# A change to a kernel

A Trainium2 kernel in raw Bass. Each change is traced through the code before it is run; then its result is given, and at the end why.

## The inputs

From the reference program:

~~~python
kernel_name = 'mk_metaformer_d2_conv_nchw128_0a6681'
~~~

The reference program's inputs, by name, type and shape:

~~~text
x: float32 [2, 128, 64, 64]
L0_conv_b1_offw: float32 [2, 128, 1, 1]
L0_conv_b1_offb: float32 [2]
L0_conv_b1_modw: float32 [1, 128, 1, 1]
L0_conv_b1_modb: float32 [1]
L0_conv_b1_regw: float32 [256, 128, 1, 1]
L0_conv_b1_gng: float32 [256]
L0_conv_b1_gnb: float32 [256]
L0_conv_b2_offw: float32 [2, 128, 1, 1]
L0_conv_b2_offb: float32 [2]
L0_conv_b2_modw: float32 [1, 128, 1, 1]
L0_conv_b2_modb: float32 [1]
L0_conv_b2_regw: float32 [256, 128, 1, 1]
L0_conv_b2_gng: float32 [256]
L0_conv_b2_gnb: float32 [256]
L0_conv_b3_offw: float32 [18, 128, 3, 3]
L0_conv_b3_offb: float32 [18]
L0_conv_b3_modw: float32 [9, 128, 3, 3]
L0_conv_b3_modb: float32 [9]
L0_conv_b3_regw: float32 [256, 128, 3, 3]
L0_conv_b3_gng: float32 [256]
L0_conv_b3_gnb: float32 [256]
L0_conv_b4_offw: float32 [98, 128, 7, 7]
L0_conv_b4_offb: float32 [98]
L0_conv_b4_modw: float32 [49, 128, 7, 7]
L0_conv_b4_modb: float32 [49]
L0_conv_b4_regw: float32 [256, 128, 7, 7]
L0_conv_b4_gng: float32 [256]
L0_conv_b4_gnb: float32 [256]
L0_conv_pool_w: float32 [256, 128, 1, 1]
L0_conv_pool_gng: float32 [256]
L0_conv_pool_gnb: float32 [256]
L0_conv_fuse_w: float32 [128, 1280, 1, 1]
L0_conv_fuse_gng: float32 [128]
L0_conv_fuse_gnb: float32 [128]
L0_ffn_router_w: float32 [128, 8]
L0_ffn_router_b: float32 [8]
L0_ffn_expert_w: float32 [8, 128, 128]
L0_ffn_expert_b: float32 [8, 128]
L1_conv_in_proj_w: float32 [512, 128]
L1_conv_dwconv_w: float32 [512, 1, 5, 5]
L1_conv_conv1d_w: float32 [256, 1, 4]
L1_conv_conv1d_b: float32 [256]
L1_conv_x_proj_w: float32 [40, 256]
L1_conv_dt_proj_w: float32 [256, 8]
L1_conv_dt_proj_b: float32 [256]
L1_conv_A_log: float32 [256, 16]
L1_conv_D: float32 [256]
L1_conv_out_proj_w: float32 [128, 256]
L1_conv_ca_fc1_w: float32 [16, 256]
L1_conv_ca_fc2_w: float32 [256, 16]
L1_conv_sa_conv_w: float32 [1, 2, 7]
L1_ffn_gate_w: float32 [64, 128]
L1_ffn_gate_b: float32 [64]
L1_ffn_weight1: float32 [64, 129, 512]
L1_ffn_weight2: float32 [64, 513, 128]
~~~

## The kernel

This version passes the check below. Parts that the changes do not touch are left out, as marked.

~~~python
from contextlib import ExitStack
import numpy as np
import concourse.bass as bass
from concourse import mybir
ALU = mybir.AluOpType
ACT = mybir.ActivationFunctionType
F32 = mybir.dt.float32
I32 = mybir.dt.int32
AX_X = mybir.AxisListType.X
P = 128
B = 2
H = W = 64
L = H * W
N = B * L
TILE = 128
TILES = N // TILE
TPG = 4
GROUPS = TILES // TPG
GPB = GROUPS // B
SPAN = TPG * TILE
O = 256
HALVES = O // P
BRANCHES = [("b4", 7), ("b3", 3), ("b1", 1), ("b2", 1)]
TAPS_OF = [k * k for _, k in BRANCHES]
TAPS = sum(TAPS_OF)
FIRST_TAP = [sum(TAPS_OF[:i]) for i in range(len(BRANCHES))]
# ... lines 27 to 33 left out
class Tally:
    def __init__(self, eng, sem, base=0):
        self.eng, self.sem, self.base, self.n = eng, sem, base, 0
    def done(self, ins):
        ins.then_inc(self.sem, 1)
        self.n += 1
    def settle(self):
        self.eng.wait_ge(self.sem, self.base + self.n)
# ... lines 42 to 49 left out
    def sb(name, shape, dt=F32):
        return ctx.enter_context(nc.sbuf_tensor(f"{tag}_{name}", shape, dt))
    def pb(name, shape, dt=F32):
        return ctx.enter_context(nc.psum_tensor(f"{tag}_{name}", shape, dt))
    def sem(name):
        held.append(nc.alloc_semaphore(f"{tag}_{name}"))
        return held[-1]
# ... lines 57 to 59 left out
        _, _, sem = tools(nc, ctx, "id")
# ... lines 61 to 71 left out
        _, _, sem = tools(nc, ctx, tag)
        cleared = sem("cleared")
# ... lines 74 to 78 left out
def layer_norm(nc, tag, ident, x_dram, tok_sb, eps, chan_at=None):
    with ExitStack() as ctx:
        sb, pb, sem = tools(nc, ctx, tag)
# ... lines 82 to 91 left out
        loaded = [sem(f"loaded{s}") for s in range(2)]
        turned = sem("turned")
# ... lines 94 to 101 left out
        steps = sem("steps")
        PER = 3 * TPG + 1
# ... lines 104 to 118 left out
            def turn(g, s):
                pe.wait_ge(loaded[s], (g + 2 - s) * 8)
                pe.wait_ge(tok_free, g + 1)
                for j in range(TPG):
                    last = nc.tensor.transpose(tok_ps[s][:, j, :], x_in[s][:, j * TILE:(j + 1) * TILE], ident[:])
                last.then_inc(turned, 1)
# ... lines 125 to 214 left out
        sb, _, sem = tools(nc, ctx, "ct")
        zeros = sb("zeros", [QSIDE, 2 * P])
        cleared = sem("cleared")
# ... lines 218 to 251 left out
        sb, _, sem = tools(nc, ctx, "ks")
# ... lines 253 to 271 left out
SLOTS = 4
def deformable(nc, ident, table, strips, offset_w, offset_b, base_pos, row_base, tap_w, y_dram, stats_sb):
# ... lines 274 to 283 left out
    LAST_TAP = [t0 + taps - 1 for t0, taps in zip(FIRST_TAP, TAPS_OF)]
    VT = TPG - 1
    with ExitStack() as ctx:
        sb, pb, sem = tools(nc, ctx, "df")
        w_sb = sb("w", [P, TAPS, O])
        corners = [sb(f"corners{s}", [P, TPG, 4, P]) for s in range(SLOTS)]
        rows = [sb(f"rows{s}", [P, TPG], I32) for s in range(SLOTS)]
# ... lines 291 to 295 left out
        weight_sb = sb("weight", [P, 2, TAPS, TPG, 4])
# ... lines 297 to 299 left out
        base_sb = sb("base", [P, 2, TAPS])
        row_sb = sb("row", [P, TILES + TPG])
        first_sb = sb("first", [P, GROUPS + 1])
# ... lines 303 to 313 left out
        turn_ps = [pb(f"turn_ps{s}", [P, SPAN]) for s in range(2)]
        acc_ps = [pb(f"acc_ps{s}", [P, HALVES, SPAN]) for s in range(2)]
        conv_ps = [pb(f"conv_ps{s}", [P, 512]) for s in range(2)]
        cleared = sem("cleared")
        loaded = sem("loaded")
# ... lines 319 to 327 left out
        steps = sem("steps")
# ... lines 329 to 338 left out
        turned = sem("turned")
# ... lines 340 to 345 left out
        stored = [sem(f"stored{br}") for br in range(len(BRANCHES))]
# ... lines 347 to 349 left out
        def group_loop(eng, unit, after=lambda g, ring, tap: None):
# ... lines 351 to 408 left out
        def _(dve):
# ... lines 410 to 505 left out
            PER_POSITION, PER_INDEX, PER_FACTOR = 6, 5, 4
            PER = PER_POSITION + PER_INDEX + PER_FACTOR + 4
# ... lines 508 to 526 left out
        def _(pe):
            pe.sem_inc(turned, 2)
            pe.sem_inc(multiplied, 2)
            def convolve(c, tile, part, parts):
                s, done = tile % 2, c * TPG + tile
                share = -(-len(conv_taps) // parts)
                if part == 0:
                    if tile % 2 == 0:
                        pe.wait_ge(patched, KMAX * (2 * c + tile // 2 + 1))
                    if not isinstance(done, int) or done >= 2:
                        pe.wait_ge(sorted_out, (done - 1) * SORTS)
                    nc.tensor.matmul(conv_ps[s][:, 0:COLS], ones[:], bias_sb[:], start=True, stop=False)
                for ky, kx in conv_taps[part * share:(part + 1) * share]:
                    middle = (ky, kx) == (HALO, HALO)
                    inner = 2 <= ky <= 4 and 2 <= kx <= 4
                    n = COLS if middle else c1 if inner else c3
                    row = ky + 2 * (tile % 2)
                    m = nc.tensor.matmul(conv_ps[s][:, 0:n], patch[:, kx, row * W:(row + 2) * W],
                                         ow_sb[:, ky, kx, 0:n], start=False, stop=middle,
                                         skip_group_check=not middle)
                    if middle:
                        m.then_inc(convolved, 1)
            def unit(g, tap):
                n, pair = g * TAPS + tap, tap % 2
                br = max(i for i, t0 in enumerate(FIRST_TAP) if t0 <= tap)
                first, last = tap == FIRST_TAP[br], tap == LAST_TAP[br]
# ... lines 553 to 674 left out
COLS_GN = B * SLOTS_IN * HALVES
def group_moments(nc, tag, average, mean, var, gamma, beta, scale, shift, cols, eps):
    with ExitStack() as ctx:
        sb, pb, sem = tools(nc, ctx, tag)
# ... lines 679 to 686 left out
        steps = sem("steps")
# ... lines 688 to 702 left out
        def _(dve):
# ... lines 704 to 714 left out
            nc.vector.tensor_tensor(gvar[:], gvar[:], ps[2][:, 0:cols], ALU.add).then_inc(spread, 1)
# ... lines 716 to 724 left out
def fuse(nc, d, y_dram, stats_sb, mean_sb, x_dram, out_dram):
    with ExitStack() as ctx:
        sb, pb, sem = tools(nc, ctx, "fu")
# ... lines 728 to 737 left out
        scale = sb("scale", [P, COLS_GN])
# ... lines 739 to 746 left out
        pooled = sb("pooled", [P, B * HALVES])
# ... lines 748 to 750 left out
        with ExitStack() as c2:
# ... lines 752 to 754 left out
            loaded = sem2("loaded")
            steps = sem2("steps")
# ... lines 757 to 791 left out
        with ExitStack() as c2:
# ... lines 793 to 819 left out
            def _(act):
                for b in range(B):
                    for h in range(HALVES):
                        c, n = column(b, SLOTS_IN - 1, h), b * HALVES + h
                        nc.scalar.activation(pooled[:, n:n + 1], mean[:, c:c + 1], ACT.Relu, bias=shift[:, c:c + 1],
                                             scale=scale[:, c:c + 1]).then_inc(pool_ready, 1)
                act.wait_ge(part, 1)
                nc.scalar.activation(pooled_part[:], part_ps[:, 0:B], ACT.Copy).then_inc(part_kept, 1)
# ... lines 828 to 860 left out
            def _(dve):
# ... lines 862 to 865 left out
                dve.wait_ge(counted, GROUPS)
                for b in range(B):
                    nc.vector.bn_aggr(mv[:], stats_f[:, b * GPB:(b + 1) * GPB, :].rearrange("p g k -> p (g k)"))\
                        .then_inc(counted, 1)
                    dve.wait_ge(counted, GROUPS + 3 * b + 1)
                    nc.vector.tensor_copy(mean_f[:, b:b + 1], mv[:, 0:1]).then_inc(counted, 1)
                    nc.vector.tensor_copy(var_f[:, b:b + 1], mv[:, 1:2]).then_inc(counted, 1)
                    dve.wait_ge(counted, GROUPS + 3 * b + 3)
        group_moments(nc, "gf", average_f, mean_f, var_f, gamma_f, beta_f, scale_f, shift_f, B, EPS_GN)
        with ExitStack() as c2:
# ... lines 876 to 880 left out
            stored = sem2("stored")
# ... lines 882 to 884 left out
            def _(sp):
                for q, (b, px) in enumerate(parts):
                    sp.dma_start(x_in[q][:], x_dram[b, :, px]).then_inc(x_loaded[q], 16)
                for q, (b, px) in enumerate(parts):
                    sp.wait_ge(added, q + 1)
                    sp.dma_start(out_dram[b, :, px], x_in[q][:]).then_inc(stored, 16)
                sp.wait_ge(stored, 16 * len(parts))
            @block.scalar
            def _(act):
                for q, (b, px) in enumerate(parts):
                    f = fused[:, q * (L // 2):(q + 1) * (L // 2)]
                    nc.scalar.activation(f, f, ACT.Relu, bias=shift_f[:, b:b + 1],
                                         scale=scale_f[:, b:b + 1]).then_inc(active, 1)
            @block.vector
            def _(dve):
                for q in range(len(parts)):
                    dve.wait_ge(active, q + 1)
                    dve.wait_ge(x_loaded[q], 16)
                    nc.vector.tensor_tensor(x_in[q][:], x_in[q][:], fused[:, q * (L // 2):(q + 1) * (L // 2)],
                                            ALU.add).then_inc(added, 1)
# ... lines 905 to 909 left out
        sb, _, _ = tools(nc, ctx, "l0")
# ... lines 911 to 929 left out
def mixture(nc, d, ident, x_dram, norm_sb, out_dram):
    E = EXPERTS
    with ExitStack() as ctx:
        sb, pb, sem = tools(nc, ctx, "mx")
# ... lines 934 to 948 left out
        at = sb("at", [P, TPG, 2])
# ... lines 950 to 961 left out
        loaded = sem("loaded")
# ... lines 963 to 979 left out
        stored = [sem(f"stored{s}") for s in range(2)]
        steps = sem("steps")
        PER = 13 + 4 * TPG
        block = ctx.enter_context(nc.Block())
        @block.sync
        def _(sp):
# ... lines 986 to 990 left out
            def turn_over(b, gl, s, ahead):
                sp.wait_ge(out_added, b * GPB + gl + 1)
                sp.dma_start(out_dram[b, :, bass.ds(gl * SPAN, SPAN)], x_in[s][:]).then_inc(stored[s], 16)
                sp.wait_ge(stored[s], (b * GPB + gl + 2 - s) * 8)
# ... lines 995 to 1004 left out
        def _(pool):
            def stage(g, s):
                nc.gpsimd.tensor_copy(xn[s][:], norm_sb[:, bass.ds(g * SPAN, SPAN)]).then_inc(xn_ready, 1)
# ... lines 1008 to 1017 left out
        def _(pe):
# ... lines 1019 to 1050 left out
            def turn_out(g):
                pe.wait_ge(mixed_done, g + 1)
                for j in range(TPG):
                    m = nc.tensor.transpose(out_ps[:, j * TILE:(j + 1) * TILE], summed[:, j, :], ident[:])
                m.then_inc(out_turned, 1)
            route(0, 0)
            with pe.Fori(0, GROUPS // 2 - 1) as i:
# ... lines 1058 to 1063 left out
            rest(GROUPS - 2, 0)
            route(GROUPS - 1, 1)
            turn_out(GROUPS - 2)
            rest(GROUPS - 1, 1)
            turn_out(GROUPS - 1)
        @block.scalar
        def _(act):
            with act.Fori(0, GROUPS) as g:
# ... lines 1072 to 1074 left out
                nc.scalar.activation(gate_t[:], gate_ps[0:E, :], ACT.Copy).then_inc(gate_kept, 1)
        @block.vector
        def _(dve):
# ... lines 1078 to 1084 left out
            with dve.Fori(0, GROUPS // 2) as i:
                for s in range(2):
                    g = 2 * i + s
                    own = Tally(dve, steps, g * PER)
                    logits = route_ps[:, 0:TPG * E].rearrange("p (j e) -> p j e", e=E)
                    dve.wait_ge(routed, g + 1)
                    own.done(v.tensor_reduce(peak[:], logits, AX_X, ALU.max))
# ... lines 1092 to 1097 left out
                    own.done(v.tensor_reduce(total[:], ez[:], AX_X, ALU.add))
# ... lines 1099 to 1101 left out
                    own.done(v.tensor_tensor(prob[:], ez[:], every(total[:]), ALU.mult))
# ... lines 1103 to 1109 left out
                        own.done(v.max_index(top_at[:, j, :], top[:, j, :], prob[:, j, :]))
                    own.settle()
                    own.done(v.tensor_copy(at[:], top_at[:, :, 0:2]))
                    own.done(v.tensor_reduce(peak[:], top[:, :, 0:2], AX_X, ALU.add))
                    own.settle()
                    own.done(v.reciprocal(peak[:], peak[:]))
                    own.settle()
                    own.done(v.tensor_tensor(share[:], top[:, :, 0:2],
                                             peak[:].unsqueeze(2).broadcast_to([P, TPG, 2]), ALU.mult))
                    numbers = number[:].unsqueeze(1).broadcast_to([P, TPG, E])
                    own.done(v.tensor_tensor(gate[:], numbers, every(at[:, :, 0]), ALU.is_equal))
                    own.done(v.tensor_tensor(pick[:], numbers, every(at[:, :, 1]), ALU.is_equal))
                    own.settle()
                    own.done(v.tensor_tensor(gate[:], gate[:], every(share[:, :, 0]), ALU.mult))
                    own.done(v.tensor_tensor(pick[:], pick[:], every(share[:, :, 1]), ALU.mult))
                    own.settle()
                    v.tensor_tensor(gate[:], gate[:], pick[:], ALU.add).then_inc(gated, 1)
                    dve.wait_ge(gated, g + 1)
                    for j in range(TPG):
                        dve.wait_ge(experted, g * TPG + j + 1)
                        own.done(v.tensor_tensor(product[:], expert_ps[j % 2][:],
                                                 gate[:, j, :].unsqueeze(2).broadcast_to([P, E, P]), ALU.mult))
                        own.settle()
                        dve.sem_inc(expert_free, 1)
                        own.done(v.tensor_reduce(mixed[:, j, :], product[:].rearrange("p e c -> p c e"), AX_X,
                                                 ALU.add))
                        own.settle()
                    dve.wait_ge(biased, g + 1)
                    v.tensor_tensor(summed[:], mixed[:], bias_ps[:], ALU.add).then_inc(mixed_done, 1)
                    dve.wait_ge(out_turned, g + 1)
                    dve.wait_ge(x_loaded[s], (i + 1) * 16)
                    v.tensor_tensor(x_in[s][:], x_in[s][:], out_ps[:], ALU.add).then_inc(out_added, 1)
                    dve.wait_ge(out_added, g + 1)
                    assert own.n == PER, own.n
def layer0_ffn(nc, d, ident, x1, x2):
    with ExitStack() as ctx:
        sb, _, _ = tools(nc, ctx, "l0f")
        norm_sb = sb("norm", [P, N])
        tok_sb = sb("tok", [P, TILES, P])
        layer_norm(nc, "ln1", ident, x1, tok_sb, 1e-5,
                   lambda b, g: norm_sb[:, bass.ds((b * GPB + g) * SPAN, SPAN)])
        mixture(nc, d, ident, x1, norm_sb, x2)
    sweep(nc)
DI = 2 * P
ZX = 2 * DI // P
DWK = 5
DWH = DWK // 2
DWP = H + 2 * DWH
STATES = 16
# ... lines 1159 to 1178 stand in the diff
        loaded = sem("loaded")
        cleared = sem("cleared")
# ... lines 1181 to 1320 stand in the diff
        sb, pb, sem = tools(nc, ctx, "at")
        fc1 = sb("fc1", [P, HALVES, RED])
        fc2 = sb("fc2", [RED, DI])
        conv1_w = sb("conv1_w", [P, HALVES, CONV1])
        spatial_w = sb("spatial_w", [TILES, 2 * SPATIAL])
        pooled = sb("pooled", [P, HALVES, 2, B])
        hidden = sb("hidden", [RED, 2, B])
        both = sb("both", [RED, B])
        channel = sb("channel", [P, HALVES, B])
        zmean = sb("zmean", [P, TILES])
        zmax = sb("zmax", [P, TILES])
        rows = sb("rows", [TILES, 2, P])
        zeros = sb("zeros", [2 * B, SPATIAL // 2])
        window = sb("window", [TILES, 2, P + SPATIAL - 1])
        acc = sb("acc", [TILES, P])
        gate = sb("gate", [TILES, P])
        ps = [pb(f"ps{i}", [P, 512]) for i in range(5)]
        loaded = sem("loaded")
        steps = sem("steps")
        pool_done = sem("pool_done")
        product = sem("product")
        hidden_done = sem("hidden_done")
        both_done = sem("both_done")
        channel_done = sem("channel_done")
        zready = sem("zready")
        zturned = sem("zturned")
        rows_done = sem("rows_done")
        written = sem("written")
        windowed = sem("windowed")
        summed = sem("summed")
        gate_done = sem("gate_done")
        block = ctx.enter_context(nc.Block())
        half = SPATIAL // 2
        @block.sync
        def _(sp):
            for dst, src in ((fc1, d["fc1"]), (fc2, d["fc2"]), (conv1_w, d["conv1_w"]),
                             (spatial_w, d["spatial_w"].partition_broadcast(TILES))):
                sp.dma_start(dst[:], src).then_inc(loaded, 16)
            sp.wait_ge(zready, 3)
            sides = zs_dram.rearrange("k b n -> (k b) n")
            sp.dma_start(sides[:, 0:half], zeros[:]).then_inc(written, 16)
            sp.dma_start(sides[:, half + L:], zeros[:]).then_inc(written, 16)
            sp.wait_ge(rows_done, 2)
            for k in range(2):
                for b in range(B):
                    t0 = b * (TILES // B)
                    sp.dma_start(zs_dram[k, b, half:half + L].rearrange("(t p) -> t p", p=P),
                                 rows[t0:t0 + TILES // B, k, :]).then_inc(written, 16)
            sp.wait_ge(written, 16 * (2 + 2 * B))
            for k in range(2):
                for b in range(B):
                    t0 = b * (TILES // B)
                    at = zs_dram[k, b]
                    src = bass.AP(tensor=at.tensor, offset=at.offset, ap=[[P, TILES // B], [1, P + SPATIAL - 1]])
                    sp.dma_start(window[t0:t0 + TILES // B, k, :], src).then_inc(windowed, 16)
# ... lines 1376 to 1379 left out
        def _(pe):
            pe.wait_ge(zready, 3)
            nc.tensor.transpose(ps[2][0:TILES, 0:P], zmean[:], ident[:]).then_inc(zturned, 1)
            nc.tensor.transpose(ps[3][0:TILES, 0:P], zmax[:], ident[:]).then_inc(zturned, 1)
            pe.wait_ge(loaded, 16 * 4)
            pe.wait_ge(pool_done, 1)
            for h in range(HALVES):
                m = nc.tensor.matmul(ps[0][0:RED, 0:2 * B], fc1[:, h, :], pooled[:, h].rearrange("p k b -> p (k b)"),
# ... lines 1388 to 1390 left out
            for h in range(HALVES):
                m = nc.tensor.matmul(ps[1][:, h * B:(h + 1) * B], fc2[:, h * P:(h + 1) * P], both[:],
# ... lines 1393 to 1395 left out
        def _(act):
            act.wait_ge(zturned, 2)
            for k in range(2):
                nc.scalar.activation(rows[:, k, :], ps[2 + k][0:TILES, 0:P], ACT.Copy).then_inc(rows_done, 1)
# ... lines 1400 to 1408 left out
        def _(dve):
            v = nc.vector
            own = Tally(dve, steps)
            v.memset(zeros[:], 0.0).then_inc(zready, 1)
            own.done(v.tensor_tensor(zmean[:], ztotal_sb[:, 0, :], ztotal_sb[:, 1, :], ALU.add))
            own.settle()
            v.tensor_scalar(zmean[:], zmean[:], 1.0 / DI, None, ALU.mult).then_inc(zready, 1)
            v.tensor_tensor(zmax[:], zpeak_sb[:, 0, :], zpeak_sb[:, 1, :], ALU.max).then_inc(zready, 1)
            for h in range(HALVES):
                own.done(v.tensor_reduce(pooled[:, h, 0, :], total_sb[:, h], AX_X, ALU.add))
                own.done(v.tensor_reduce(pooled[:, h, 1, :], peak_sb[:, h], AX_X, ALU.max))
            own.settle()
            v.tensor_scalar(pooled[:, :, 0, :], pooled[:, :, 0, :], 1.0 / L, None, ALU.mult).then_inc(pool_done, 1)
            dve.wait_ge(hidden_done, 1)
            v.tensor_tensor(both[:], hidden[:, 0, :], hidden[:, 1, :], ALU.add).then_inc(both_done, 1)
            dve.wait_ge(channel_done, 1)
            dve.wait_ge(loaded, 16 * 4)
            for h in range(HALVES):
                for b in range(B):
                    own.done(v.tensor_scalar(conv1_sb[:, h, b, :], conv1_w[:, h, :], channel[:, h, b:b + 1], None,
                                             ALU.mult))
            dve.wait_ge(windowed, 16 * 2 * B)
            for n in range(2 * SPATIAL):
                k, tap = n // SPATIAL, n % SPATIAL
                src = window[:, k, tap:tap + P]
                if n == 0:
                    v.tensor_scalar(acc[:], src, spatial_w[:, 0:1], None, ALU.mult).then_inc(summed, 1)
                else:
                    dve.wait_ge(summed, n)
                    v.scalar_tensor_tensor(out=acc[:], in0=src, scalar=spatial_w[:, n:n + 1], in1=acc[:],
                                           op0=ALU.mult, op1=ALU.add).then_inc(summed, 1)
            own.settle()
def causal(nc, tag, d, b, u_dram, conv1_sb, xs_sb):
    with ExitStack() as ctx:
        sb, _, sem = tools(nc, ctx, tag)
        u = [sb(f"u{h}", [P, CONV1 - 1 + L]) for h in range(HALVES)]
        bias = sb("bias", [P, HALVES])
        loaded = [sem(f"loaded{h}") for h in range(HALVES)]
        cleared = sem("cleared")
        steps = sem("steps")
# ... lines 1449 to 1454 left out
        def _(sp):
            for h in range(HALVES):
                sp.dma_start(u[h][:, CONV1 - 1:], u_dram[h, b]).then_inc(loaded[h], 16)
            sp.dma_start(bias[:], d["conv1_b"]).then_inc(loaded[0], 16)
        @block.vector
        def _(dve):
            for h in range(HALVES):
                nc.vector.memset(u[h][:, 0:CONV1 - 1], 0.0).then_inc(cleared, 1)
            dve.wait_ge(cleared, HALVES)
            n = 0
            for h in range(HALVES):
                dve.wait_ge(loaded[h], 32 if h == 0 else 16)
                for k in range(CONV1):
                    for q in range(PARTS):
# ... lines 1469 to 1471 left out
                        if k == 0:
                            ins = nc.vector.tensor_scalar(dst, src, w, None, ALU.mult)
                        else:
                            dve.wait_ge(steps, n - PARTS + 1)
                            ins = nc.vector.scalar_tensor_tensor(out=dst, in0=src, scalar=w, in1=dst,
                                                                 op0=ALU.mult, op1=ALU.add)
                        ins.then_inc(steps, 1)
                        n += 1
        @block.scalar
        def _(act):
            act.wait_ge(loaded[0], 32)
            for h in range(HALVES):
                for q in range(PARTS):
                    act.wait_ge(steps, h * CONV1 * PARTS + (CONV1 - 1) * PARTS + q + 1)
                    part = xs_sb[:, h, q * LP:(q + 1) * LP]
                    nc.scalar.activation(part, part, ACT.Silu, bias=bias[:, h:h + 1]).then_inc(active, 1)
def step_sizes(nc, tag, d, b, xs_sb, delta_sb, du_sb, bc_dram):
    SERIES = (1.0 / 5, -1.0 / 4, 1.0 / 3, -1.0 / 2, 1.0)
    LIMIT = 2.0 ** -5
    with ExitStack() as ctx:
        sb, pb, sem = tools(nc, ctx, tag)
# ... lines 1493 to 1506 left out
        loaded = sem("loaded")
# ... lines 1508 to 1513 left out
        stored = sem("stored")
# ... lines 1515 to 1519 left out
        done = sem("done")
        steps = sem("steps")
        ACTS = 4
        acts = sem("acts")
        PER = 2 * (len(SERIES) + 4)
        block = ctx.enter_context(nc.Block())
        @block.sync
        def _(sp):
# ... lines 1528 to 1531 left out
            with sp.Fori(0, GPB // 2) as i:
                for s in range(2):
                    c = 2 * i + s
                    sp.wait_ge(bc_kept, c + 1)
                    sp.dma_start(bc_dram[b, :, bass.ds(c * SPAN, SPAN)], bc[s][:]).then_inc(stored, 16)
                    sp.wait_ge(stored, (c + 1) * 16)
# ... lines 1538 to 1560 left out
        def _(act):
# ... lines 1562 to 1565 left out
            with act.Fori(0, GPB // 2) as i:
                for s in range(2):
                    c = 2 * i + s
                    act.wait_ge(lowered, c + 1)
                    nc.scalar.activation(low[:], low_ps[0:DT_RANK, :], ACT.Copy).then_inc(kept, 1)
                    act.wait_ge(bc_done, c + 1)
                    act.wait_ge(bc_free, c + 1)
                    nc.scalar.activation(bc[s][:], bc_ps[0:2 * STATES, :], ACT.Copy).then_inc(bc_kept, 1)
# ... lines 1574 to 1585 left out
                    for h in range(HALVES):
                        nc.scalar.activation(e_sb[h][:], e_sb[h][:], ACT.Exp, scale=-1.0).then_inc(acts, 1)
# ... lines 1588 to 1593 left out
        def _(dve):
# ... lines 1595 to 1597 left out
            with dve.Fori(0, GPB) as c:
                own = Tally(dve, steps, c * PER)
                both = range(HALVES)
# ... lines 1601 to 1621 left out
                for h in both:
                    at = bass.ds(c * SPAN, SPAN)
# ... lines 1624 to 1626 left out
CHUNK = 1024
def scan(nc, tag, d, b, ident, xs_sb, delta_sb, du_sb, y_sb, bc_dram):
    CHUNKS = L // CHUNK
    BANKS = CHUNK // 512
    LANES = STATES * HALVES
    with ExitStack() as ctx:
        sb, pb, sem = tools(nc, ctx, tag)
# ... lines 1634 to 1645 left out
        loaded = sem("loaded")
# ... lines 1647 to 1671 left out
        def _(sp):
            sp.dma_start(a_log[:], d["a_log"]).then_inc(loaded, 16)
            sp.dma_start(skip[:], d["skip"]).then_inc(loaded, 16)
            with sp.Fori(0, CHUNKS) as ch:
                with sp.Fori(0, STATES // 2) as i:
                    for s in range(2):
                        n = 2 * i + s
                        k = ch * STATES + n
                        at = bass.ds(ch * CHUNK, CHUNK)
# ... lines 1681 to 1687 left out
        def _(act):
# ... lines 1689 to 1691 left out
            with act.Fori(0, CHUNKS) as ch:
                with act.Fori(0, STATES) as n:
                    for h in range(HALVES):
                        u = (ch * STATES + n) * HALVES + h
                        act.wait_ge(scanned, u + 2)
                        nc.scalar.activation(decay_ps[:], delta_sb[:, h, bass.ds(ch * CHUNK, CHUNK)], ACT.Exp,
                                             scale=a_sb[:, h, bass.ds(n, 1)]).then_inc(decayed, 1)
        @block.gpsimd
        def _(pool):
            pool.sem_inc(b_used, 2)
            with pool.Fori(0, CHUNKS) as ch:
                with pool.Fori(0, STATES // 2) as i:
                    for s in range(2):
                        k = ch * STATES + 2 * i + s
                        pool.wait_ge(b_loaded[s], (ch * (STATES // 2) + i + 1) * 16)
                        for h in range(HALVES):
                            pool.wait_ge(scanned, k * HALVES + h + 1)
                            pool.sem_inc(driving, 1)
                            nc.gpsimd.tensor_tensor(drive[h][:], du_sb[:, h, bass.ds(ch * CHUNK, CHUNK)],
                                                    b_row[s][:], ALU.mult).then_inc(driven, 1)
# ... lines 1712 to 1714 left out
        def _(dve):
# ... lines 1716 to 1721 left out
            v.tensor_scalar(a_sb[:], a_exp[:], -1.0, None, ALU.mult).then_inc(a_done, 1)
            dve.wait_ge(loaded, 32)
            with dve.Fori(0, CHUNKS) as ch:
                def body(n, s, pair):
                    k = ch * STATES + n
                    for h in range(HALVES):
                        u = k * HALVES + h
                        at = carry[:, bass.ds(n, 1), h] if not isinstance(n, int) else carry[:, n, h:h + 1]
# ... lines 1730 to 1732 left out
                        v.tensor_tensor_scan(out=state_ps[:], data0=decay_ps[:], data1=drive[h][:], initial=at,
                                             op0=ALU.mult, op1=ALU.add).then_inc(scanned, 1)
                        dve.wait_ge(scanned, u + 3)
                        if h == 0:
                            dve.wait_ge(c_loaded[s], (ch * (STATES // 2) + pair + 1) * 16)
                        dve.wait_ge(added, u + 1)
                        v.tensor_tensor(read[h][s][:], state_ps[:], c_row[s][:], ALU.mult).then_inc(read_done, 1)
                        v.tensor_copy(at, state_ps[:, CHUNK - 1:CHUNK]).then_inc(carried, 1)
# ... lines 1741 to 1750 left out
                at = bass.ds(ch * CHUNK, CHUNK)
                for h in range(HALVES):
                    v.scalar_tensor_tensor(out=y_sb[:, h, at], in0=xs_sb[:, h, at], scalar=skip[:, h:h + 1],
                                           in1=y_ps[h][:].rearrange("p k n -> p (k n)"), op0=ALU.mult,
                                           op1=ALU.add).then_inc(y_written, 1)
# ... lines 1756 to 1774 left out
def gate_and_project(nc, tag, d, b, y_sb, u_dram, gate_dram, x_dram, out_dram):
    with ExitStack() as ctx:
        sb, pb, sem = tools(nc, ctx, tag)
# ... lines 1778 to 1784 left out
        loaded = [sem(f"loaded{s}") for s in range(2)]
# ... lines 1786 to 1790 left out
        stored = sem("stored")
# ... lines 1792 to 1794 left out
        def _(sp):
            sp.dma_start(out_w[:], d["out_w"]).then_inc(w_loaded, 16)
            def load(c, s):
                at = bass.ds(c * SPAN, SPAN) if not isinstance(c, int) else slice(c * SPAN, (c + 1) * SPAN)
# ... lines 1799 to 1802 left out
            def store(c, s):
                at = bass.ds(c * SPAN, SPAN) if not isinstance(c, int) else slice(c * SPAN, (c + 1) * SPAN)
# ... lines 1805 to 1847 left out
def layer1_conv(nc, d, ident, x2, x3):
    def scratch(name, shape):
        return nc.dram_tensor(name, shape, F32, kind="Internal").ap()
    u_dram = scratch("u", [ZX, B, P, L])
# ... lines 1852 to 1854 left out
    with ExitStack() as ctx:
        sb, _, _ = tools(nc, ctx, "l1")
        conv1_sb = sb("conv1", [P, HALVES, B, CONV1])
        with ExitStack() as c1:
            sb1, _, _ = tools(nc, c1, "l1a")
            norm_sb = sb1("norm", [P, N])
            total_sb = sb1("total", [P, HALVES, B, GPB])
            peak_sb = sb1("peak", [P, HALVES, B, GPB])
            ztotal_sb = sb1("ztotal", [P, HALVES, TILES])
            zpeak_sb = sb1("zpeak", [P, HALVES, TILES])
# ... lines 1865 to 1883 left out
SPECIALISTS = 64
HIDDEN = 512
HCH = HIDDEN // P
EPG = 4
# ... lines 1888 to 1892 left out
def choose(nc, d, ident, norm_sb, tok_sb, chosen, pooled_sb, w1, w2, w_loaded):
    with ExitStack() as ctx:
        sb, pb, sem = tools(nc, ctx, "ch")
# ... lines 1896 to 1904 left out
        turn_ps = [pb(f"turn_ps{s}", [P, 512]) for s in range(2)]
        pool_ps = [pb(f"pool_ps{b}", [P, 512]) for b in range(B)]
        cleared = sem("cleared")
        loaded = sem("loaded")
        product = sem("product")
        kept = sem("kept")
        peaked = sem("peaked")
        exped = sem("exped")
        steps = sem("steps")
        picked = sem("picked")
        turned = sem("turned")
        turn_kept = sem("turn_kept")
        pooled = sem("pooled")
# ... lines 1918 to 1924 left out
        def _(sp):
            sp.wait_ge(cleared, 1)
            for b in range(B):
                rows = slice(b * SPECIALISTS, (b + 1) * SPECIALISTS)
# ... lines 1929 to 2001 left out
def specialists(nc, d, ident, pooled_sb, back_sb, w1, w2, w_loaded):
    with ExitStack() as ctx:
        sb, pb, sem = tools(nc, ctx, "sx")
# ... lines 2005 to 2023 left out
        cleared = sem("cleared")
# ... lines 2025 to 2037 left out
        def _(pe):
# ... lines 2039 to 2044 left out
            def first(g, s, use):
                pe.wait_ge(w_loaded[s], (use + 1) * 32)
                pe.wait_ge(pre_done, g + 1)
                for e in range(EPG):
                    x = pooled_sb[:, :, bass.ds(g * EPG + e, 1)].rearrange("p b e -> p (b e)")
                    for j in range(HCH):
                        at = (e * HCH + j) * B
# ... lines 2052 to 2078 left out
        def _(dve):
# ... lines 2080 to 2092 left out
            def bias_second(g, s):
                dve.wait_ge(second_done, g + 1)
                at = bass.ds(g * EPG, EPG)
# ... lines 2096 to 2108 left out
        def _(act):
# ... lines 2110 to 2122 left out
            for b in range(B):
                rows = slice(b * SPECIALISTS, (b + 1) * SPECIALISTS)
                nc.scalar.activation(back_sb[b][rows, :], back_ps[rows, 0:P], ACT.Copy).then_inc(back_kept, 1)
            act.wait_ge(back_kept, B)
def give_back(nc, chosen, back_sb, x_dram, out_dram):
    with ExitStack() as ctx:
        sb, pb, sem = tools(nc, ctx, "gb")
        x = [sb(f"x{s}", [P, 2 * SPAN]) for s in range(4)]
        ps = [pb(f"ps{s}", [P, 2, SPAN]) for s in range(4)]
        loaded = [sem(f"loaded{s}") for s in range(4)]
        product = sem("product")
        summed = sem("summed")
        stored = sem("stored")
# ... lines 2136 to 2138 left out
        def _(sp):
            for b in range(B):
                for q in range(PARTS):
                    n = b * PARTS + q
                    at = slice(q * 2 * SPAN, (q + 1) * 2 * SPAN)
# ... lines 2144 to 2157 left out
        def _(pe):
            for b in range(B):
                for q in range(PARTS):
# ... lines 2161 to 2163 left out
                    for k in range(2):
                        at = (2 * q + k) * SPAN
# ... lines 2166 to 2175 left out
def layer1_ffn(nc, d, ident, x3, out):
    with ExitStack() as ctx:
        sb, _, sem = tools(nc, ctx, "l1f")
        chosen = sb("chosen", [P, L])
        back_sb = [sb(f"back{b}", [P, P]) for b in range(B)]
        pooled_sb = sb("pooled", [P, B, SPECIALISTS])
# ... lines 2182 to 2184 left out
        with ExitStack() as c1:
            sb1, _, _ = tools(nc, c1, "l1n")
            norm_sb = sb1("norm", [P, N])
# ... lines 2188 to 2197 left out
        sb, _, _ = tools(nc, ctx, "main")
        ident = sb("ident", [P, P])
# ... lines 2200 to 2213 left out
    base = np.zeros((P, 2, TAPS), np.float32)
    at = 0
    for _, k in BRANCHES:
        for tap in range(k * k):
# ... lines 2218 to 2220 left out
    rows = np.tile((2.0 * (np.arange(TILES) % (TILES // B))).astype(np.float32), (P, 1))
# ... lines 2222 to 2242 left out
    at = np.arange(P)
# ... lines 2244 to 2290 left out
~~~

## The check

Each version is built for the chip and then run in the instruction-level simulator with its race detector on. The run must end, and the outputs must be finite and agree with the reference within bounds. A version can fail by a data race, a semaphore race, a deadlock, NaN or inf, wrong values, a read of memory that it has not written, or a refusal by the build. The simulator fills memory that was never written with NaN and refuses most reads of bytes that still belong to an earlier tile.

## Change 1, to the kernel above

~~~diff
--- before.py
+++ after.py
@@ -1159,20 +1159,29 @@
 DT_RANK = 8
 CONV1 = 4
 SPATIAL = 7
-PE_TAPS = 11
+PE_TAPS = 8
+POOL_TAPS = 6
 def project_and_filter(nc, d, ident, norm_sb, u_dram, total_sb, peak_sb, ztotal_sb, zpeak_sb):
     taps = [(ky, kx) for ky in range(DWK) for kx in range(DWK)]
-    pe_taps, v_taps = taps[:PE_TAPS], taps[PE_TAPS:]
+    pe_taps, pool_taps, v_taps = taps[:PE_TAPS], taps[PE_TAPS:PE_TAPS + POOL_TAPS], taps[PE_TAPS + POOL_TAPS:]
     NV = len(v_taps)
     ROWS = SPAN // W
-    ITEMS = [(blk, b) for blk in range(ZX) for b in range(B)]
+    CHUNKS = ZX * GROUPS
+    AHEAD = 6
+    BEHIND = 4
+    def item(m):
+        return m // GROUPS, m // GPB % B, m % GPB
+    def needs_rows(m):
+        return m + 2 if m % GPB < GPB - 1 else m + 1
     with ExitStack() as ctx:
         sb, pb, sem = tools(nc, ctx, "dw")
         in_w = sb("in_w", [P, ZX * P])
         dw_w = sb("dw_w", [P, ZX, DWK * DWK])
         diag = [sb(f"diag{s}", [P, PE_TAPS, P]) for s in range(2)]
         padded = [sb(f"padded{s}", [P, DWP, DWP]) for s in range(2)]
+        aside = [sb(f"aside{s}", [P, SPAN]) for s in range(4)]
         u = [sb(f"u{s}", [P, SPAN]) for s in range(4)]
+        junk = sb("junk", [P, SPAN])
         proj_ps = [pb(f"proj_ps{s}", [P, SPAN]) for s in range(2)]
         conv_ps = [pb(f"conv_ps{s}", [P, SPAN]) for s in range(4)]
         turn_ps = [pb(f"turn_ps{s}", [P, TPG, P]) for s in range(2)]
@@ -1181,140 +1190,195 @@
         projected = sem("projected")
         placed = sem("placed")
         diagonals = sem("diagonals")
-        item_done = sem("item_done")
         conv_done = sem("conv_done")
-        conv_read = sem("conv_read")
+        pooled = sem("pooled")
+        pool_steps = sem("pool_steps")
+        joined = sem("joined")
         filtered = sem("filtered")
         stored = [sem(f"stored{s}") for s in range(4)]
-        u_free = sem("u_free")
         turned = sem("turned")
+        totalled = sem("totalled")
+        peaked = sem("peaked")
         steps = sem("steps")
         block = ctx.enter_context(nc.Block())
+        def rows_at(m, ky, kx):
+            c = m % GPB
+            return padded[m // GPB % 2][:, c * ROWS + ky:c * ROWS + ky + ROWS, kx:kx + W]
+        def image(tile):
+            return tile[:].rearrange("p (r c) -> p r c", c=W)
+        def weight(m, tap):
+            t = tap[0] * DWK + tap[1]
+            return dw_w[:, item(m)[0], t:t + 1]
+        def is_z(m):
+            return item(m)[0] >= ZX // 2
         @block.sync
         def _(sp):
             sp.dma_start(in_w[:], d["in_w"]).then_inc(loaded, 16)
             sp.dma_start(dw_w[:], d["dw_w"]).then_inc(loaded, 16)
-            sp.sem_inc(u_free, 4)
-            for n, (blk, b) in enumerate(ITEMS):
-                with sp.Fori(0, GPB // 4) as i:
-                    for s in range(4):
-                        c = 4 * i + s
-                        sp.wait_ge(filtered, n * GPB + c + 1)
-                        sp.dma_start(u_dram[blk, b, :, bass.ds(c * SPAN, SPAN)], u[s][:]).then_inc(stored[s], 16)
-                        sp.wait_ge(stored[s], (n * (GPB // 4) + i + 1) * 16)
-                        sp.sem_inc(u_free, 1)
+            for m in range(CHUNKS):
+                blk, b, c = item(m)
+                sp.wait_ge(filtered, m + 1)
+                sp.dma_start(u_dram[blk, b, :, c * SPAN:(c + 1) * SPAN], u[m % 4][:]).then_inc(stored[m % 4], 16)
+            for s in range(4):
+                sp.wait_ge(stored[s], 16 * (CHUNKS // 4))
         @block.gpsimd
         def _(pool):
             for s in range(2):
                 nc.gpsimd.memset(padded[s][:], 0.0).then_inc(cleared, 1)
+            pool.wait_ge(loaded, 32)
+            n = 0
+            for first in range(0, CHUNKS, 2):
+                for m in (first, first + 1):
+                    pool.wait_ge(placed, needs_rows(m))
+                    if m >= 4:
+                        pool.wait_ge(joined, m - 3)
+                    nc.gpsimd.tensor_scalar(image(aside[m % 4]), rows_at(m, *pool_taps[0]), weight(m, pool_taps[0]),
+                                            None, ALU.mult).then_inc(pool_steps, 1)
+                    n += 1
+                for k, tap in enumerate(pool_taps[1:]):
+                    for m in (first, first + 1):
+                        pool.wait_ge(pool_steps, n - 1)
+                        into = image(aside[m % 4])
+                        ins = nc.gpsimd.scalar_tensor_tensor(out=into, in0=rows_at(m, *tap), scalar=weight(m, tap),
+                                                             in1=into, op0=ALU.mult, op1=ALU.add)
+                        if k == POOL_TAPS - 2:
+                            ins.then_inc(pooled, 1)
+                        else:
+                            ins.then_inc(pool_steps, 1)
+                            n += 1
         @block.tensor
         def _(pe):
             pe.wait_ge(loaded, 32)
-            def project(n, c, s):
-                blk, b = ITEMS[n]
-                pe.wait_ge(placed, n * GPB + c + 1)
-                nc.tensor.matmul(proj_ps[s][:], in_w[:, blk * P:(blk + 1) * P],
-                                 norm_sb[:, bass.ds(b * L + c * SPAN, SPAN)], start=True, stop=True)\
+            pe.wait_ge(cleared, 2)
+            def project(m):
+                blk, b, c = item(m)
+                if m >= 2:
+                    pe.wait_ge(placed, m - 1)
+                nc.tensor.matmul(proj_ps[m % 2][:], in_w[:, blk * P:(blk + 1) * P],
+                                 norm_sb[:, b * L + c * SPAN:b * L + (c + 1) * SPAN], start=True, stop=True)\
                     .then_inc(projected, 1)
-            def convolve(n, c, s):
-                pe.wait_ge(conv_read, n * GPB + c + 1)
-                for k, (ky, kx) in enumerate(pe_taps):
-                    m = nc.tensor.matmul(conv_ps[s][:], diag[ITEMS[n][0] % 2][:, k, :],
-                                         padded[n % 2][:, bass.ds(c * ROWS + ky, ROWS), kx:kx + W],
-                                         start=(k == 0), stop=(k == PE_TAPS - 1))
-                m.then_inc(conv_done, 1)
-            def turn(n, c, s):
-                if ITEMS[n][0] < ZX // 2:
+            def convolve(m):
+                blk = item(m)[0]
+                pe.wait_ge(placed, needs_rows(m))
+                pe.wait_ge(diagonals, (blk + 1) * PE_TAPS)
+                if m >= 4:
+                    pe.wait_ge(filtered, m - 3)
+                for k, tap in enumerate(pe_taps):
+                    ins = nc.tensor.matmul(conv_ps[m % 4][:], diag[blk % 2][:, k, :], rows_at(m, *tap),
+                                           start=(k == 0), stop=(k == PE_TAPS - 1))
+                ins.then_inc(conv_done, 1)
+            def turn(m):
+                if not is_z(m):
                     return
-                pe.wait_ge(filtered, n * GPB + c + 1)
+                z = m - CHUNKS // 2
+                pe.wait_ge(filtered, m + 1)
+                if z >= 2:
+                    pe.wait_ge(totalled, m - 1)
+                    pe.wait_ge(peaked, m - 1)
                 for j in range(TPG):
-                    m = nc.tensor.transpose(turn_ps[s % 2][:, j, :], u[s][:, j * TILE:(j + 1) * TILE], ident[:])
-                m.then_inc(turned, 1)
-            pe.wait_ge(cleared, 2)
-            pe.wait_ge(item_done, 1)
-            with pe.Fori(0, GPB // 2) as i:
-                for s in range(2):
-                    project(0, 2 * i + s, s)
-            for n in range(len(ITEMS)):
-                pe.wait_ge(placed, (n + 1) * GPB + 2)
-                pe.wait_ge(diagonals, (ITEMS[n][0] + 1) * PE_TAPS)
-                if n + 1 < len(ITEMS):
-                    pe.wait_ge(item_done, n + 2)
-                with pe.Fori(0, GPB // 4) as i:
-                    for pair in range(2):
-                        for s in (2 * pair, 2 * pair + 1):
-                            convolve(n, 4 * i + s, s)
-                            if n + 1 < len(ITEMS):
-                                project(n + 1, 4 * i + s, s % 2)
-                        for s in (2 * pair, 2 * pair + 1):
-                            turn(n, 4 * i + s, s)
+                    ins = nc.tensor.transpose(turn_ps[m % 2][:, j, :], u[m % 4][:, j * TILE:(j + 1) * TILE], ident[:])
+                ins.then_inc(turned, 1)
+            for m in range(AHEAD):
+                project(m)
+            for m in range(CHUNKS):
+                convolve(m)
+                if m + AHEAD < CHUNKS:
+                    project(m + AHEAD)
+                if m >= BEHIND:
+                    turn(m - BEHIND)
+            for m in range(CHUNKS - BEHIND, CHUNKS):
+                turn(m)
         @block.scalar
         def _(act):
             act.wait_ge(loaded, 32)
             act.wait_ge(cleared, 2)
-            act.sem_inc(placed, 2)
-            def place(n, c, s):
-                act.wait_ge(projected, n * GPB + c + 1)
-                nc.scalar.activation(padded[n % 2][:, bass.ds(DWH + c * ROWS, ROWS), DWH:DWH + W],
-                                     proj_ps[s][:].rearrange("p (r c) -> p r c", c=W), ACT.Copy).then_inc(placed, 1)
-            for n, (blk, b) in enumerate(ITEMS):
-                if b == 0:
-                    act.wait_ge(item_done, max(1, B * (blk - 1) + 2))
-                    for k, (ky, kx) in enumerate(pe_taps):
-                        t = ky * DWK + kx
-                        nc.scalar.activation(diag[blk % 2][:, k, :], ident[:], ACT.Copy,
-                                             scale=dw_w[:, blk, t:t + 1]).then_inc(diagonals, 1)
-                with act.Fori(0, GPB // 2) as i:
-                    for s in range(2):
-                        place(n, 2 * i + s, s)
+            def diagonal(blk):
+                if blk >= 2:
+                    act.wait_ge(conv_done, (blk - 1) * GROUPS)
+                for k, (ky, kx) in enumerate(pe_taps):
+                    t = ky * DWK + kx
+                    nc.scalar.activation(diag[blk % 2][:, k, :], ident[:], ACT.Copy,
+                                         scale=dw_w[:, blk, t:t + 1]).then_inc(diagonals, 1)
+            def place(m):
+                c = m % GPB
+                act.wait_ge(projected, m + 1)
+                if m > 14:
+                    act.wait_ge(filtered, m - 14)
+                nc.scalar.activation(padded[m // GPB % 2][:, DWH + c * ROWS:DWH + (c + 1) * ROWS, DWH:DWH + W],
+                                     image(proj_ps[m % 2]), ACT.Copy).then_inc(placed, 1)
+            def add_up(m):
+                blk, b, c = item(m)
+                if not is_z(m):
+                    act.wait_ge(filtered, m + 1)
+                    nc.scalar.activation(junk[:], u[m % 4][:], ACT.Copy,
+                                         accum_out=total_sb[:, blk, b, c:c + 1]).then_inc(totalled, 1)
+                    return
+                act.wait_ge(turned, m + 1 - CHUNKS // 2)
+                for j in range(TPG):
+                    at = b * (TILES // B) + c * TPG + j
+                    ins = nc.scalar.activation(junk[:, j * P:(j + 1) * P], turn_ps[m % 2][:, j, :], ACT.Copy,
+                                               accum_out=ztotal_sb[:, blk - ZX // 2, at:at + 1])
+                ins.then_inc(totalled, 1)
+            diagonal(0)
+            for m in range(AHEAD):
+                place(m)
+            for m in range(CHUNKS):
+                if m + AHEAD < CHUNKS:
+                    if (m + AHEAD) % GROUPS == 0:
+                        diagonal((m + AHEAD) // GROUPS)
+                    place(m + AHEAD)
+                if m >= BEHIND:
+                    add_up(m - BEHIND)
+            for m in range(CHUNKS - BEHIND, CHUNKS):
+                add_up(m)
         @block.vector
         def _(dve):
             v = nc.vector
+            own = Tally(dve, steps)
             dve.wait_ge(loaded, 32)
-            dve.sem_inc(item_done, 2)
-            dve.sem_inc(conv_read, 4)
-            PER = 2 * (NV + 3)
-            for n, (blk, b) in enumerate(ITEMS):
-                dve.wait_ge(placed, (n + 1) * GPB + 2)
-                with dve.Fori(0, GPB // 4) as i:
-                    for pair in range(2):
-                        own = Tally(dve, steps, (n * (GPB // 2) + 2 * i + pair) * PER)
-                        slots = (2 * pair, 2 * pair + 1)
-                        for k, (ky, kx) in enumerate(v_taps):
-                            t = ky * DWK + kx
-                            for s in slots:
-                                c = 4 * i + s
-                                rows = padded[n % 2][:, bass.ds(c * ROWS + ky, ROWS), kx:kx + W]
-                                w = dw_w[:, blk, t:t + 1]
-                                image = u[s][:].rearrange("p (r c) -> p r c", c=W)
-                                if k == 0:
-                                    dve.wait_ge(u_free, n * GPB + c + 1)
-                                    own.done(v.tensor_scalar(image, rows, w, None, ALU.mult))
-                                else:
-                                    dve.wait_ge(steps, own.base + own.n - 1)
-                                    own.done(v.scalar_tensor_tensor(out=image, in0=rows, scalar=w, in1=image,
-                                                                    op0=ALU.mult, op1=ALU.add))
-                        for s in slots:
-                            dve.wait_ge(steps, own.base + own.n - 1)
-                            dve.wait_ge(conv_done, n * GPB + 4 * i + s + 1)
-                            own.done(v.tensor_tensor(u[s][:], u[s][:], conv_ps[s][:], ALU.add))
-                        own.settle()
-                        dve.sem_inc(conv_read, 2)
-                        dve.sem_inc(filtered, 2)
-                        for s in slots:
-                            c = 4 * i + s
-                            if blk < ZX // 2:
-                                own.done(v.tensor_reduce(total_sb[:, blk, b, bass.ds(c, 1)], u[s][:], AX_X, ALU.add))
-                                own.done(v.tensor_reduce(peak_sb[:, blk, b, bass.ds(c, 1)], u[s][:], AX_X, ALU.max))
-                            else:
-                                z = blk - ZX // 2
-                                tile = bass.ds(b * (TILES // B) + c * TPG, TPG)
-                                dve.wait_ge(turned, (n - ZX // 2 * B) * GPB + c + 1)
-                                own.done(v.tensor_reduce(ztotal_sb[:, z, tile], turn_ps[s % 2][:], AX_X, ALU.add))
-                                own.done(v.tensor_reduce(zpeak_sb[:, z, tile], turn_ps[s % 2][:], AX_X, ALU.max))
-                        own.settle()
-                        assert own.n == PER
-                dve.sem_inc(item_done, 1)
+            def peak_z(m):
+                blk, b, c = item(m)
+                at = b * (TILES // B) + c * TPG
+                dve.wait_ge(turned, m + 1 - CHUNKS // 2)
+                v.tensor_reduce(zpeak_sb[:, blk - ZX // 2, at:at + TPG], turn_ps[m % 2][:], AX_X,
+                                ALU.max).then_inc(peaked, 1)
+            for first in range(0, CHUNKS, 2):
+                both = (first, first + 1)
+                for k, tap in enumerate(v_taps[:-1]):
+                    for m in both:
+                        if k == 0:
+                            dve.wait_ge(placed, needs_rows(m))
+                            dve.wait_ge(conv_done, m + 1)
+                        else:
+                            dve.wait_ge(steps, own.n - 1)
+                        into = image(conv_ps[m % 4])
+                        own.done(v.scalar_tensor_tensor(out=into, in0=rows_at(m, *tap), scalar=weight(m, tap),
+                                                        in1=into, op0=ALU.mult, op1=ALU.add))
+                for m in both:
+                    if m >= BEHIND and is_z(m - BEHIND):
+                        peak_z(m - BEHIND)
+                for m in both:
+                    dve.wait_ge(steps, own.n - 1 if m == first else own.n - 1)
+                    dve.wait_ge(pooled, m + 1)
+                    own.done(v.tensor_tensor(conv_ps[m % 4][:], conv_ps[m % 4][:], aside[m % 4][:], ALU.add))
+                for m in both:
+                    dve.wait_ge(steps, own.n - 1 if m == first else own.n)
+                    dve.sem_inc(joined, 1)
+                    if m >= 4:
+                        dve.wait_ge(stored[m % 4], 16 * (m // 4))
+                        dve.wait_ge(totalled, m - 3)
+                    v.scalar_tensor_tensor(out=image(u[m % 4]), in0=rows_at(m, *v_taps[-1]),
+                                           scalar=weight(m, v_taps[-1]), in1=image(conv_ps[m % 4]),
+                                           op0=ALU.mult, op1=ALU.add).then_inc(filtered, 1)
+                for m in both:
+                    if is_z(m):
+                        continue
+                    blk, b, c = item(m)
+                    dve.wait_ge(filtered, m + 1)
+                    v.tensor_reduce(peak_sb[:, blk, b, c:c + 1], u[m % 4][:], AX_X, ALU.max).then_inc(peaked, 1)
+            for m in range(CHUNKS - BEHIND, CHUNKS):
+                peak_z(m)
+            dve.wait_ge(peaked, CHUNKS)
 def attention(nc, d, ident, total_sb, peak_sb, ztotal_sb, zpeak_sb, conv1_sb, zs_dram, gate_dram):
     RED = DI // 16
     with ExitStack() as ctx:
~~~

### Trace

1. The diff, hunk by hunk.
   - Constants: `PE_TAPS` goes from 11 to 8 and `POOL_TAPS = 6` is new, so the 25 taps split 8/6/11. `CHUNKS = ZX * GROUPS` = 4·16 = 64, `AHEAD = 6`, `BEHIND = 4`.
   - Buffers: `diag` shrinks to 8 taps. `aside` (4 × 2 KiB per partition) and `junk` (2 KiB) are new. PSUM is unchanged: `proj_ps` 2, `conv_ps` 4, `turn_ps` 2.
   - Semaphores: `item_done`, `conv_read` and `u_free` go. `pooled`, `pool_steps`, `joined`, `totalled` and `peaked` come.
   - SP: unrolled stores of `u[m % 4]`, with waits only on `filtered` and at the end.
   - Pool: six taps per chunk into `aside`.
   - PE: `project`, `convolve` and `turn` are unrolled.
   - ACT: `diagonal`, `place`, and `add_up` with `accum_out`.
   - DVE: ten taps accumulate in `conv_ps`, then the `aside` join, the last tap into `u`, and the peaks.

2. Space. Each `turn_ps` or `conv_ps` tensor is 512 fp32, one bank, and 2+4+2 = 8 banks fit. SBUF grows by 8 + 2 KiB and `diag` gives back 2·3·512 B = 3 KiB. Growth is 7 KiB and the outer total cannot be formed.

3. Is `padded` overwritten too early? `place(m)` reuses the rows of chunk m-16, which chunk m-15 also reads. The wait is `filtered, m - 14`, meaning chunks 0..m-15 are filtered. At m=15 it asks for 1, at m=16 for 2 (chunks 0 and 1), at m=63 for 49 (through chunk 48). `filtered` for a chunk follows `conv_done` and `pooled` of it, so PE and Pool reads are covered. Closed.

4. Are the rows there before they are read? `needs_rows(m)` gives m+2 for c<7, so chunk m+1 is placed; at c=7 it gives m+1 and the rows below are zero border. The border zeroes are covered because ACT waits `cleared, 2` before its first `placed` increment. Closed.

5. `proj_ps`: `project(m)` waits `placed, m - 1`, so place(m-2) has read the bank. `conv_ps`: `convolve(m)` waits `filtered, m - 3`, so chunk m-4 has left. `diag`: `diagonal(2)` waits `conv_done, 16`, all of block 0; `diagonal(3)` waits 32. Closed.

6. `u` reuse. The last tap for m waits `stored[m % 4], 16 * (m // 4)` and `totalled, m - 3`. At m=4 these are 16 and 1. For z chunks `totalled` follows `turned`, so PE has read the slot as well. The next store on that slot follows `filtered`, so two stores never share a semaphore in flight. SP ends at 16·16 = 256 per slot. Closed.

7. Deadlock? DVE pair (first, first+1) needs `totalled` first-3 and first-2, from `add_up(first-4)` and `add_up(first-3)`. ACT reaches them after `place(first+6)` and `place(first+7)`, needing PE's projects in trips first and first+1. Those convolves need `filtered` up to first-2, the previous pair. For z, take pair (40, 41): `peak_z(37)` needs turn(37) in PE trip 41, which needs `totalled` 36 and `peaked` 36, both for chunk 35, from the previous pair. In the tail, turn(62) waits `peaked, 61`, supplied by `peak_z(60)` in DVE's final loop. No cycle is found.

8. DVE chain: before each tap pair `own.n - 1` is the same chunk's last step. With n=2, m=0 waits 1; after `done` n=3, m=1 waits 2. The joins increment `steps` too, so m=1 still waits correctly. At the last tap `own.done` is no longer called, and the code switches to `own.n` for the second chunk. That is right on DVE.

9. Does Pool's chain handle the same switch? Pair (0, 1): the two `tensor_scalar` give steps 1 and 2. k=0: m=0 waits 1 and becomes 3; m=1 waits 2 and becomes 4. k=1 gives 5, 6; k=2 gives 7, 8; k=3 gives 9 (m=0) and 10 (m=1), so n=10. At k=4, `POOL_TAPS - 2` = 4: m=0 runs `pool.wait_ge(pool_steps, n - 1)` = 9, its own predecessor. It increments `pooled` and leaves n at 10. m=1 then waits again for 9. Its predecessor, the writer of `aside[1]`, is step 10.
   So the final `scalar_tensor_tensor` on `aside[1]` reads `into` and writes it with no wait on the instruction that wrote it. Only m=0's final tap stands between, and Pool does not wait on that either. The `joined` wait belongs to another pair and does not help. The same gap recurs in all 32 pairs.

10. Does Pool order this alone? The Trainium skill's GPSIMD page says completion does not hold back the next Pool instruction, and warns specifically of reads of partitions another core wrote. Here each core keeps its own partitions, so silicon may be benign. But the kernel places a semaphore wait for every other such same-engine dependence, including those at distance two, and the detector looks for an ordering by waits. This pair has none.

11. Is `turn_ps` safe between its two readers? `add_up(m)` on ACT waits `turned, m + 1 - CHUNKS // 2` and reads `turn_ps[m % 2]`. `peak_z(m)` on DVE waits the same value and reads the same bank. For m=32 both waits pass at 1, and neither engine waits for the other's `totalled` or `peaked`. The PSUM page of the Trainium skill states that a ScalarE read with a VectorE read on one bank and quadrant raises the collision error. This is a second unordered meeting.

12. Remaining: `junk` is rewritten by ACT with no wait, but never read; ACT is a strict FIFO. DVE operands take one tensor from PSUM each, and Pool touches only SBUF. Whether the builder accepts `nc.gpsimd.scalar_tensor_tensor` the Trainium skill does not say. Tap sums over 8+6+11 = 25 cover the filter once.

13. Weighing: slot counts and queue cycles close. The missing wait at Pool's last tap for the odd chunk is met first, in pair (0, 1), and is present on every schedule; the shared `turn_ps` bank comes from chunk 32 on. Both are unordered accesses, so the forecast is a data race.

Verdict before the run: it fails with a data race (chance of passing: 8 in 100).

### Result

The version was refused by the build.

~~~text
ValueError: I-7126: Engine Pool is invalid for TensorScalarPtr instruction. Must be DVE. A scalar_tensor_tensor runs only on the Vector engine (DVE), and the compiler refuses the program. Use nc.vector.scalar_tensor_tensor
  line 2267, in build: layer1_conv(nc, d, ident, x2, x3)
  line 1931, in layer1_conv: project_and_filter(nc, d, ident, norm_sb, u_dram, total_sb, peak_sb, ztotal_sb, zpeak_sb)
  line 1224, in project_and_filter: @block.gpsimd
  line 1242, in _: ins = nc.gpsimd.scalar_tensor_tensor(out=into, in0=rows_at(m, *tap), scalar=weight(m, tap),
~~~

## Trying a fix

The message says that `scalar_tensor_tensor` builds a TensorScalarPtr instruction that only DVE may run. The change moved six taps to Pool; the first uses `nc.gpsimd.tensor_scalar`, which the traceback passed, and the other five use the refused call at line 1242. A repair needs Pool forms of multiply and add: `tensor_scalar` into a product buffer, then `tensor_tensor` into `aside`. Moving the taps to DVE would undo the split. The same loop let the odd chunk's last tap wait for step 9 instead of 10; settling after each product pair and each sum pair closes that. Two unordered reuses are mended too: ACT and DVE reading one `turn_ps` bank, and `junk` rewritten by ACT; a wait is also added where `u` is rewritten by DVE after its own peak read.

~~~diff
--- before.py
+++ after.py
@@ -1183,4 +1183,5 @@
         u = [sb(f"u{s}", [P, SPAN]) for s in range(4)]
         junk = sb("junk", [P, SPAN])
+        term = [sb(f"term{s}", [P, SPAN]) for s in range(2)]
         proj_ps = [pb(f"proj_ps{s}", [P, SPAN]) for s in range(2)]
         conv_ps = [pb(f"conv_ps{s}", [P, SPAN]) for s in range(4)]
@@ -1227,5 +1228,5 @@
                 nc.gpsimd.memset(padded[s][:], 0.0).then_inc(cleared, 1)
             pool.wait_ge(loaded, 32)
-            n = 0
+            own = Tally(pool, pool_steps)
             for first in range(0, CHUNKS, 2):
                 for m in (first, first + 1):
@@ -1233,18 +1234,15 @@
                     if m >= 4:
                         pool.wait_ge(joined, m - 3)
-                    nc.gpsimd.tensor_scalar(image(aside[m % 4]), rows_at(m, *pool_taps[0]), weight(m, pool_taps[0]),
-                                            None, ALU.mult).then_inc(pool_steps, 1)
-                    n += 1
-                for k, tap in enumerate(pool_taps[1:]):
+                    own.done(nc.gpsimd.tensor_scalar(image(aside[m % 4]), rows_at(m, *pool_taps[0]),
+                                                     weight(m, pool_taps[0]), None, ALU.mult))
+                for tap in pool_taps[1:]:
                     for m in (first, first + 1):
-                        pool.wait_ge(pool_steps, n - 1)
-                        into = image(aside[m % 4])
-                        ins = nc.gpsimd.scalar_tensor_tensor(out=into, in0=rows_at(m, *tap), scalar=weight(m, tap),
-                                                             in1=into, op0=ALU.mult, op1=ALU.add)
-                        if k == POOL_TAPS - 2:
-                            ins.then_inc(pooled, 1)
-                        else:
-                            ins.then_inc(pool_steps, 1)
-                            n += 1
+                        own.done(nc.gpsimd.tensor_scalar(image(term[m % 2]), rows_at(m, *tap), weight(m, tap),
+                                                         None, ALU.mult))
+                    own.settle()
+                    for m in (first, first + 1):
+                        own.done(nc.gpsimd.tensor_tensor(aside[m % 4][:], aside[m % 4][:], term[m % 2][:], ALU.add))
+                    own.settle()
+                pool.sem_inc(pooled, 2)
         @block.tensor
         def _(pe):
@@ -1309,4 +1307,6 @@
             def add_up(m):
                 blk, b, c = item(m)
+                if m > 0:
+                    act.wait_ge(totalled, m)
                 if not is_z(m):
                     act.wait_ge(filtered, m + 1)
@@ -1341,4 +1341,5 @@
                 at = b * (TILES // B) + c * TPG
                 dve.wait_ge(turned, m + 1 - CHUNKS // 2)
+                dve.wait_ge(totalled, m + 1)
                 v.tensor_reduce(zpeak_sb[:, blk - ZX // 2, at:at + TPG], turn_ps[m % 2][:], AX_X,
                                 ALU.max).then_inc(peaked, 1)
@@ -1368,4 +1369,5 @@
                         dve.wait_ge(stored[m % 4], 16 * (m // 4))
                         dve.wait_ge(totalled, m - 3)
+                        dve.wait_ge(peaked, m - 3)
                     v.scalar_tensor_tensor(out=image(u[m % 4]), in0=rows_at(m, *v_taps[-1]),
                                            scalar=weight(m, v_taps[-1]), in1=image(conv_ps[m % 4]),
~~~

Pool now issues only forms that the build already took. Each pair makes 22 steps, settled before `pooled` rises by 2, so product and sum are ordered. The new `totalled` wait in `peak_z` asks for counts that the last tap of that pair needs anyway, and no cycle appears. `term` adds 4 KiB per partition, with the outer total not printed. The remaining risks are that space, `accum_out` on ACT, and a fault in the parts that the refusal kept from running. Chance of passing: 72 in 100.

The patched version passed the check.

The run confirms that the build takes `tensor_scalar` and `tensor_tensor` on Pool and that the tile `term` fits; the patched version was not run on a chip. The patch cures the refusal and keeps six Pool taps. Settling both chunks, with `pool.sem_inc(pooled, 2)`, orders more than each chunk's own chain needs. The waits for `junk`, `u` and `turn_ps` were not tested alone. "needs anyway" fails in the tail: no last tap asks for `peak_z(60)`'s count of 61.

## Why change 1 failed

The deciding rule comes from the message: this fused multiply-add runs only on the Vector engine. The refusal concerns the engine of the instruction, so no count or order of semaphores matters to it. Before the change the filter was protected because every `scalar_tensor_tensor` in it was issued through `v`, and Pool there only cleared `padded`.

On a chip. The build refuses this version, so no program exists and nothing reaches a chip.

The trace in hindsight. Step 12 went wrong. It met `nc.gpsimd.scalar_tensor_tensor` and left the builder's answer open, and step 13 then left it out of the ranking. The code gave a warning: every printed `scalar_tensor_tensor` of the kernel before the change is issued through `nc.vector` or the alias `v`. That is a hint; the rule itself comes from the message.

Step 7 names the wrong pair: `filtered, m - 3` at m = first+1 asks for count first-2, which is chunks through first-3 and so the pair before the previous one; its finding of no cycle is unaffected.

Step 9's arithmetic recounts correctly, but no run shows that race; the patched version settles Pool's steps. Step 11's pairing was real in the printed code, not run; the patched version makes `peak_z` wait `totalled, m + 1`. Step 12 excused `junk` by ACT's FIFO, which does not order such an unwaited rewrite for the detector; the patched version adds a wait there, and no run shows whether it was needed. Step 10 says that the kernel waits at every other same-engine dependence, yet those `junk` rewrites have no wait. Step 6 left out DVE's own peak read of `u` for the chunks before 32; the patched version waits `peaked, m - 3` there.

To carry over. When a change moves a fused operation such as `scalar_tensor_tensor` to another engine, settle first whether that engine may issue it, before any semaphore is counted; an operation seen only on Vector elsewhere in the kernel is a reason to rank a build refusal.
